# A change to a kernel

A Trainium2 kernel in raw Bass. Each change is traced through the code before it is run; then its result is given, and at the end why.

## The inputs

From the reference program:

~~~python
kernel_name = 'mk_conv_preact_d4_conv_nhwc256_0eda12'
~~~

The reference program's inputs, by name, type and shape:

~~~text
x: float32 [8, 32, 32, 256]
L0_conv_Wq: float32 [256, 256]
L0_conv_Wk: float32 [256, 256]
L0_conv_Wv: float32 [256, 256]
L0_conv_Wo: float32 [256, 256]
L0_conv_ln_g: float32 [32]
L0_conv_ln_b: float32 [32]
L1_conv_W_up: float32 [1024, 256]
L1_conv_conv_w: float32 [512, 1, 4]
L1_conv_conv_b: float32 [512]
L1_conv_Wq: float32 [128, 4, 4]
L1_conv_Wk: float32 [128, 4, 4]
L1_conv_Wv: float32 [128, 4, 4]
L1_conv_W_i: float32 [8, 1536]
L1_conv_b_i: float32 [8]
L1_conv_W_f: float32 [8, 1536]
L1_conv_b_f: float32 [8]
L1_conv_norm_w: float32 [512]
L1_conv_skip: float32 [512]
L1_conv_W_down: float32 [256, 512]
L2_conv_qkv_w: float32 [768, 256]
L2_conv_qkv_b: float32 [768]
L2_conv_proj_w: float32 [256, 256]
L2_conv_proj_b: float32 [256]
L2_conv_rpb: float32 [8, 13, 13]
L3_conv_w_qkv: float32 [768, 256]
L3_conv_w_qn: float32 [32]
L3_conv_w_kn: float32 [32]
L3_conv_w_wp: float32 [16, 256]
L3_conv_b_wp: float32 [16]
L3_conv_w_on: float32 [256]
L3_conv_w_out: float32 [256, 256]
~~~

## The kernel

This version passes the check below. Parts that the changes do not touch are left out, as marked.

~~~python
import concourse.bass as bass
from concourse import mybir
from contextlib import ExitStack
import numpy as np
F32 = mybir.dt.float32
BF16 = mybir.dt.bfloat16
ALU = mybir.AluOpType
ACT = mybir.ActivationFunctionType
AX = mybir.AxisListType
B, SIDE, C = 8, 32, 256
T = SIDE * SIDE
P = 128
NT = T // P
HALVES = C // P
ROWS = P // SIDE
NH = 8
HD = C // NH
BANK = 512
INNER = 512
DH = INNER // NH
IT = INNER // P
TAPS = 4
WIN = 7
NEG = -1.0e30
MASKW = (2 * (NT - 1) * ROWS + ROWS) * SIDE
class Layer:
    def __init__(self, nc, ctx, tag):
        self.nc, self.ctx, self.tag, self.sems = nc, ctx, tag, []
        self.ps = ctx.enter_context(nc.psum_tensor(tag + "_psum", [P, 8 * BANK], F32))
    def sb(self, name, shape, dt=F32):
        return self.ctx.enter_context(self.nc.sbuf_tensor(self.tag + "_" + name, shape, dt))
    def sem(self, name):
        s = self.ctx.enter_context(self.nc.semaphore(self.tag + "_" + name))
        self.sems.append(s)
        return s
    def barrier_and_clear(self):
        nums = sorted(s.num for s in self.sems)
        starts = [n for n in nums if n - 1 not in nums]
        ends = [n + 1 for n in nums if n + 1 not in nums]
        for first, end in zip(starts, ends):
            self.nc.all_engine_barrier(sems_to_clear=range(first, end))
class Chain:
    def __init__(self, sem):
        self.sem, self.n = sem, 0
    def restart(self):
        self.n = 0
    def __call__(self, eng, ins):
        self.n += 1
        ins.then_inc(self.sem, 1)
        eng.wait_ge(self.sem, self.n)
def shape_constants():
    f = np.float32
    c = {}
    tok = np.arange(T)
    part = np.arange(P)
    pr, pc = part // SIDE, part % SIDE
    half = 1.0 / 10000.0 ** np.linspace(0.0, 1.0, HD // 2)
    angle = np.repeat(half, 2).astype(f)
    index = (tok // SIDE + tok % SIDE).astype(f)
    ph = (np.tile(angle, P // HD)[:, None] * index[None, :]).astype(f)
    sign = np.where(part % 2 == 0, -1.0, 1.0)[:, None]
    c["rot_cos"] = np.cos(ph).astype(f)
    c["rot_sin"] = (np.sin(ph) * sign).astype(f)
    decay = np.log(1.0 - 2.0 ** (-2.0 - 5.0 * np.arange(NH) / NH))
    rel = np.arange(MASKW // SIDE) - (NT - 1) * ROWS
    col = np.arange(SIDE)
    d = np.abs(rel[None, :, None] - pr[:, None, None]) + np.abs(col[None, None, :] - pc[:, None, None])
    c["decay"] = np.exp(d[:, None] * decay[None, :, None, None]).reshape(P, NH * MASKW).astype(f)
    line = np.exp(np.abs(col[:, None] - col[None, :])[None] * decay[:, None, None]).sum(-1)
    rowsum = (line[:, :, None] * line[:, None, :]).reshape(NH, T)
    scale = np.repeat(HD ** -0.5 / np.sqrt(rowsum), HD, 0)
    scale = scale.reshape(HALVES, P, T).transpose(1, 0, 2)
    c["rot_cos_q"] = (np.cos(ph)[:, None] * scale).reshape(P, HALVES * T).astype(f)
    c["rot_sin_q"] = ((np.sin(ph) * sign)[:, None] * scale).reshape(P, HALVES * T).astype(f)
    c["group_mean"] = np.kron(np.eye(P // 8), np.full((8, 8), 1.0 / 8.0)).astype(f)
    c["head_mean"] = np.kron(np.eye(P // HD), np.full((HD, HD), 1.0 / HD)).astype(f)
    c["ident"] = np.eye(P, dtype=f)
    c["causal"] = np.where(part[:, None] <= part[None, :], 0.0, NEG).astype(f)
    head = np.arange(NH)
    row = 32 * (head // 2) + head % 2
    c["gate_pick"] = np.zeros((P, 2 * P), f)
    for s in range(4):
        for k in range(2):
            c["gate_pick"][32 * s + NH * (1 - k) + head, k * P + row] = 1.0
    c["row_pick"] = np.zeros((P, 2 * NH), f)
    c["row_pick"][row, head] = c["row_pick"][row, NH + head] = 1.0
    c["minus_pick"] = -c["row_pick"][:, 0:NH]
    c["strip_pick"] = np.kron(np.eye(IT), np.ones((32, 1))).astype(f)
    c["spread"] = np.zeros((P, P), f)
    c["head_sum"] = np.zeros((P, 32), f)
    c["head_ones"] = np.zeros((P, 2 * 32), f)
    for r in range(2):
        c["spread"][r::32, r * DH:(r + 1) * DH] = 1.0
        c["head_sum"][r * DH:(r + 1) * DH, r] = 1.0 / DH
        c["head_ones"][:, r * 32 + r] = 1.0
    inside = neighbours()[2]
    c["window"] = np.where(inside, 0.0, NEG).reshape(9, 16, NKEY)
    c["window"] = np.tile(c["window"].transpose(1, 0, 2).reshape(16, 9 * NKEY), (NH, 1)).astype(f)
    q, k = np.arange(16), np.arange(NKEY)
    dr = (k // KEYS)[None] - (q // TILE)[:, None] - WIN // 2
    dc = (k % KEYS)[None] - (q % TILE)[:, None] - WIN // 2
    inside = (np.abs(dr) <= WIN // 2) & (np.abs(dc) <= WIN // 2)
    c["dist"] = np.tile(np.where(inside, np.sqrt(dr * dr + dc * dc), 0.0), (NH, 1)).astype(f)
    c["outside"] = np.tile(np.where(inside, 0.0, NEG), (1, STEP)).astype(f)
    c["pick"] = np.zeros((P, 64), f)
    c["pick"][q[:, None], (np.arange(4) * 16)[None] + q[:, None]] = 1.0
    return c
# ... lines 108 to 121 left out
def groupnorm(nc, L, g, x_in, xn, bank, b, load=None):
    with nc.Block() as block:
        if load is not None:
            @block.sync
            def _(sp):
                sp.dma_start(x_in[:, :, :], load[b, :, :, :]).then_inc(g.loaded, 16)
        @block.vector
        def _(dve):
            if load is not None:
                dve.wait_ge(g.loaded, 16)
            for hf in range(HALVES):
                for s in range(T // BANK):
                    i = nc.vector.bn_stats(g.stats[:, hf, s, :], x_in[:, hf, s * BANK:(s + 1) * BANK])
            g.v(dve, i)
            for hf in range(HALVES):
                i = nc.vector.bn_aggr(g.mv[:, hf, :], g.stats[:, hf, :, :].rearrange("p s k -> p (s k)"))
            g.v(dve, i)
            g.v(dve, nc.vector.tensor_tensor(g.sq[:, :], g.mv[:, :, 0], g.mv[:, :, 0], ALU.mult))
            nc.vector.tensor_tensor(g.mv[:, :, 1], g.mv[:, :, 1], g.sq[:, :], ALU.add).then_inc(g.chan, 1)
            dve.wait_ge(g.group, 1)
            g.v(dve, nc.vector.tensor_copy(g.gm[:, :], bank[:, 0:2 * HALVES]))
            gm = g.gm[:, :].rearrange("p (h k) -> p h k", k=2)
            g.v(dve, nc.vector.tensor_tensor(g.sq[:, :], gm[:, :, 0], gm[:, :, 0], ALU.mult))
            g.v(dve, nc.vector.tensor_tensor(g.sq[:, :], gm[:, :, 1], g.sq[:, :], ALU.subtract))
            nc.vector.tensor_scalar(g.sq[:, :], g.sq[:, :], 0.0, 1e-5, ALU.max, ALU.add).then_inc(g.var, 1)
            dve.wait_ge(g.sd, 1)
            g.v(dve, nc.vector.reciprocal(g.rstd[:, :], g.root[:, :]))
            g.v(dve, nc.vector.scalar_tensor_tensor(g.shift[:, :], gm[:, :, 0], -1.0, g.rstd[:, :],
                                                    ALU.mult, ALU.mult))
            for hf in range(HALVES):
                i = nc.vector.tensor_scalar(xn[:, hf, :], x_in[:, hf, :], g.rstd[:, hf:hf + 1],
                                            g.shift[:, hf:hf + 1], ALU.mult, ALU.add)
            g.v(dve, i)
        @block.tensor
        def _(pe):
            pe.wait_ge(g.chan, 1)
            nc.tensor.matmul(bank[:, 0:2 * HALVES], g.group_mean[:, :],
                             g.mv[:, :, :].rearrange("p h k -> p (h k)"), start=True, stop=True).then_inc(g.group, 1)
        @block.scalar
        def _(act):
            act.wait_ge(g.var, 1)
            nc.scalar.activation(g.root[:, :], g.sq[:, :], ACT.Sqrt).then_inc(g.sd, 1)
# ... lines 164 to 179 left out
def load_all(nc, L, pairs):
    done = L.sem("weights")
    with nc.Block() as block:
        @block.sync
        def _(sp):
            for n, (dst, src) in enumerate(pairs):
                if n % 2 == 0:
                    sp.dma_start(dst, src).then_inc(done, 16)
            sp.wait_ge(done, 16 * len(pairs))
        @block.scalar
        def _(act):
            for n, (dst, src) in enumerate(pairs):
                if n % 2 == 1:
                    act.dma_start(dst, src).then_inc(done, 16)
# ... lines 194 to 198 left out
    def __init__(self, L, parts=None):
# ... lines 200 to 337 left out
def layer0_order():
    order = [("gn", 0)]
    for b in range(B):
        order += [("q", b, 0), ("k", b, 0)]
        if b > 0:
            order += [("var", b - 1, 0), ("var", b - 1, 1)]
        order += [("q", b, 1), ("k", b, 1), ("v", b, 0), ("v", b, 1)]
        for n in range(QUADS):
            order += [("s", b, n, 0), ("s", b, n, 1)]
            if b > 0 and n in (3, 5):
                order.append(("out", b - 1, n // 2 - 1))
            if b + 1 < B and n == 22:
                order.append(("gn", b + 1))
    order += [("var", B - 1, 0), ("var", B - 1, 1), ("out", B - 1, 0), ("out", B - 1, 1)]
    return order
def layer0(nc, A, x, y):
    with ExitStack() as ctx:
        L = Layer(nc, ctx, "l0")
        PS = L.ps
        ring = Ring(L, layer0_order(), RING, 0, T)
        vstep = Chain(L.sem("vstep"))
        wq = L.sb("wq", [P, HALVES, C])
        wk = L.sb("wk", [P, HALVES, C])
        wv = L.sb("wv", [P, HALVES, C])
        wo = L.sb("wo", [P, HALVES, C])
        cosq = L.sb("rot_cos_q", [P, HALVES, T])
        sinq = L.sb("rot_sin_q", [P, HALVES, T])
        cosk = L.sb("rot_cos_k", [P, T])
        sink = L.sb("rot_sin_k", [P, T])
        decay = L.sb("decay", [P, NH, MASKW])
        head_mean = L.sb("head_mean", [P, P])
        group_mean = L.sb("group_mean", [P, P])
        ln_g = L.sb("ln_g", [P, 1])
        ln_b = L.sb("ln_b", [P, 1])
        ones = L.sb("ones", [P, HD])
        eps = L.sb("eps", [P, 1])
        wmean = L.sb("wv_mean", [P, HALVES, NH])
        stats = L.sb("gn_stats", [P, HALVES, 2, 6])
        mv = L.sb("gn_mean_var", [P, HALVES, 2])
        sqm = L.sb("gn_mean2", [P, HALVES])
        gm = L.sb("gn_group", [P, HALVES, 2])
        negm = L.sb("gn_negmean", [P, HALVES])
        var = L.sb("gn_var", [P, HALVES])
        rstd = L.sb("gn_rstd", [P, HALVES])
        xT = [L.sb(f"xT{s}", [P, HALVES, T]) for s in range(2)]
        xn = L.sb("xn", [P, HALVES, T])
        qk = L.sb("qk", [P, 2 * HALVES, T])
        sw = L.sb("swapped", [P, 2, T])
        V = L.sb("V", [P, NT, C])
        probs = L.sb("probs", [P, 3, 4, BANK])
        sizes = L.sb("sizes", [P, 2, 4, BANK])
        O = L.sb("O", [P, HALVES, T])
        D = L.sb("D", [P, HALVES, T])
        gT = xn
        square = sizes[:, 0, :, :].rearrange("p (h a) n -> p h (a n)", h=HALVES)
        x_loaded = [L.sem("x_loaded0"), L.sem("x_loaded1")]
        gn_stats, gn_mean, gn_var, gn_log, gn_root, xn_ready = (L.sem(n) for n in (
            "gn_stats_ready", "gn_mean_ready", "gn_var_ready", "gn_log_ready", "gn_root_ready", "xn_ready"))
        pstep = Chain(L.sem("pstep"))
        sw_ready, rot_done = L.sem("sw_ready"), L.sem("rot_done")
        sized, weighed, summed = L.sem("sized"), L.sem("weighed"), L.sem("summed")
        o_copied, d_copied, den_ready = L.sem("o_copied"), L.sem("d_copied"), L.sem("den_ready")
        squared, log_ready, inv_ready, y_ready, g_ready = (L.sem(n) for n in (
            "squared", "log_ready", "inv_ready", "y_ready", "g_ready"))
        stored = [L.sem("stored0"), L.sem("stored1")]
        def wview(w):
            return w.rearrange("(k p) n -> p k n", p=P)
        load_all(nc, L, [
            (wq[:, :, :], wview(A["L0_WqT"])), (wk[:, :, :], wview(A["L0_WkT"])),
            (wv[:, :, :], wview(A["L0_WvT"])), (wo[:, :, :], wview(A["L0_WoT"])),
            (group_mean[:, :], A["group_mean"]), (head_mean[:, :], A["head_mean"]),
            (cosq[:, :, :].rearrange("p h n -> p (h n)"), A["rot_cos_q"]),
            (sinq[:, :, :].rearrange("p h n -> p (h n)"), A["rot_sin_q"]),
            (cosk[:, :], A["rot_cos"]), (sink[:, :], A["rot_sin"]),
            (decay[:, 0:4, :].rearrange("p h n -> p (h n)"), A["decay"][:, 0:4 * MASKW]),
            (decay[:, 4:8, :].rearrange("p h n -> p (h n)"), A["decay"][:, 4 * MASKW:8 * MASKW]),
            (ln_g[:, :], A["L0_ln_g"]), (ln_b[:, :], A["L0_ln_b"]),
        ])
        with nc.Block() as block:
            @block.vector
            def _(dve):
                nc.vector.memset(eps[:, :], 1e-5)
                nc.vector.memset(ones[:, :], 1.0)
                heads = wv[:, :, :].rearrange("p k (h d) -> p k h d", d=HD)
                vstep(dve, nc.vector.tensor_reduce(wmean[:, :, :], heads, axis=AX.X, op=ALU.add))
# ... lines 423 to 428 stand in the diff
            return b * QUADS + n, n // (2 * NT), n // NT % 2, n % NT
        with nc.Block() as block:
            @block.sync
            def _(sp):
                for b in range(2):
                    sp.dma_start(xT[b][:, :, :], x[b, :, :, :]).then_inc(x_loaded[b], 16)
                for b in range(B):
                    for m in range(HALVES):
                        ring.is_taken(sp, ("out", b, m))
                        sp.dma_start(y[b, :, m, :], xT[b % 2][:, m, :]).then_inc(stored[b % 2], 16)
                    if b + 2 < B:
                        sp.wait_ge(stored[b % 2], 32 * (b // 2 + 1))
                        sp.dma_start(xT[b % 2][:, :, :], x[b + 2, :, :, :]).then_inc(x_loaded[b % 2], 16)
                for s in range(2):
                    sp.wait_ge(stored[s], 32 * (B // 2))
            @block.tensor
            def _(pe):
                def group_norm(b):
                    pe.wait_ge(gn_stats, b + 1)
                    ring.may_fill(pe, ("gn", b))
                    nc.tensor.matmul(ring.region(("gn", b))[:, 0:2 * HALVES], group_mean[:, :],
                                     mv[:, :, :].rearrange("p h k -> p (h k)"), start=True,
                                     stop=True).then_inc(ring.filled(("gn", b)), 1)
                def unit(name, w):
                    g = name[2]
                    ring.may_fill(pe, name)
                    out = ring.region(name)
                    for n in range(2):
                        i = project(nc, out[:, n * BANK:(n + 1) * BANK], w, xn, g, n * BANK, (n + 1) * BANK)
                    i.then_inc(ring.filled(name), 1)
                def values(b, j):
                    ring.may_fill(pe, ("v", b, j))
                    out = ring.region(("v", b, j))
                    for t in range(4):
                        i = project_tokens(nc, out[:, t * C:(t + 1) * C], xn, wv, 4 * j + t)
                    i.then_inc(ring.filled(("v", b, j)), 1)
                def variance(b, g):
                    pe.wait_ge(squared, HALVES * b + g + 1)
                    ring.may_fill(pe, ("var", b, g))
                    out = ring.region(("var", b, g))
                    for n in range(2):
                        i = nc.tensor.matmul(out[:, n * BANK:(n + 1) * BANK], head_mean[:, :],
                                             square[:, g, n * BANK:(n + 1) * BANK], start=True, stop=True)
                    i.then_inc(ring.filled(("var", b, g)), 1)
                def project_out(b, m):
                    pe.wait_ge(g_ready, HALVES * (b + 1))
                    ring.may_fill(pe, ("out", b, m))
                    out = ring.region(("out", b, m))
                    for n in range(2):
                        i = project(nc, out[:, n * BANK:(n + 1) * BANK], wo, gT, m, n * BANK, (n + 1) * BANK)
                    i.then_inc(ring.filled(("out", b, m)), 1)
                def scores(b, n):
                    N, g, m, J = quad(b, n)
                    if n % (2 * NT) == 0:
                        pe.wait_ge(rot_done, 4 * b + 2 * g + 2)
                    for p in range(2):
                        name = ("s", b, n, p)
                        ring.may_fill(pe, name)
                        out = ring.region(name)
                        for a in range(2):
                            r = (2 * p + a) * HD
                            i = nc.tensor.matmul(out[:, a * BANK:(a + 1) * BANK],
                                                 qk[r:r + HD, HALVES + g, J * P:(J + 1) * P],
                                                 qk[r:r + HD, g, m * BANK:(m + 1) * BANK], start=True, stop=True)
                        i.then_inc(ring.filled(name), 1)
                def weigh(b, n):
                    N, g, m, J = quad(b, n)
                    if n < NT and J % 4 == 0:
                        ring.is_taken(pe, ("v", b, J // 4))
                    if J == 0 and N > 0:
                        pe.wait_ge(o_copied, N // NT)
                    for p in range(2):
                        ring.is_taken(pe, ("s", b, n, p))
                    for a in range(4):
                        h = 4 * g + a
                        i = nc.tensor.matmul(PS[a * HD:(a + 1) * HD, 6 * BANK:7 * BANK], V[:, J, h * HD:(h + 1) * HD],
                                             probs[:, N % 3, a, :], start=(J == 0), stop=(J == NT - 1))
                    i.then_inc(weighed, 1)
                def add_sizes(b, n):
                    N, g, m, J = quad(b, n)
# ... lines 509 to 511 left out
                    for a in range(4):
                        i = nc.tensor.matmul(PS[a * HD:(a + 1) * HD, 7 * BANK:8 * BANK], ones[:, :],
                                             sizes[:, N % 2, a, :], start=(J == 0), stop=(J == NT - 1))
# ... lines 515 to 545 left out
            def _(dve):
# ... lines 547 to 627 left out
            def _(act):
# ... lines 629 to 638 left out
                def size(b, n):
# ... lines 640 to 644 left out
                    nc.scalar.activation(sizes[:, N % 2, :, :], probs[:, N % 3, :, :], ACT.Abs).then_inc(sized, 1)
# ... lines 646 to 692 left out
            def _(pool):
                def group_scale(b):
                    ring.is_taken(pool, ("gn", b))
                    pstep(pool, nc.gpsimd.tensor_tensor(var[:, :], gm[:, :, 0], gm[:, :, 0], ALU.mult))
                    pstep(pool, nc.gpsimd.tensor_tensor(var[:, :], gm[:, :, 1], var[:, :], ALU.subtract))
                    nc.gpsimd.tensor_scalar(var[:, :], var[:, :], 0.0, 1e-5, ALU.max, ALU.add).then_inc(gn_var, 1)
                    pool.wait_ge(gn_root, b + 1)
                    if b > 0:
                        ring.is_full(pool, ("v", b - 1, 1))
                    if b > 1:
                        ring.is_full(pool, ("out", b - 2, 1))
                    for hf in range(HALVES):
                        nc.gpsimd.tensor_scalar(xn[:, hf, :], xT[b % 2][:, hf, :], negm[:, hf:hf + 1], rstd[:, hf:hf + 1],
                                                ALU.add, ALU.mult).then_inc(xn_ready, 1)
                def rotate(b, u, to, sin):
                    U = 4 * b + u
                    pool.wait_ge(sw_ready, U + 1)
                    pstep(pool, nc.gpsimd.tensor_tensor(sw[:, U % 2, :], sw[:, U % 2, :], sin, ALU.mult))
                    ring.is_taken(pool, ("k" if u % 2 else "q", b, u // 2))
                    nc.gpsimd.tensor_tensor(qk[:, to, :], qk[:, to, :], sw[:, U % 2, :], ALU.add).then_inc(rot_done, 1)
                def denominator(b, k):
                    s = slice((k % 2) * BANK, (k % 2 + 1) * BANK)
                    pool.wait_ge(d_copied, 4 * b + k + 1)
                    pstep(pool, nc.gpsimd.tensor_scalar(D[:, k // 2, s], D[:, k // 2, s], 50000.0, 1.0, ALU.min, ALU.max))
                    nc.gpsimd.tensor_tensor(D[:, k // 2, s], D[:, k // 2, s], D[:, k // 2, s], ALU.mult).then_inc(den_ready, 1)
                group_scale(0)
                for b in range(B):
                    rotate(b, 0, 0, sinq[:, 0, :])
                    rotate(b, 1, HALVES, sink[:, :])
                    rotate(b, 2, 1, sinq[:, 1, :])
                    rotate(b, 3, HALVES + 1, sink[:, :])
                    denominator(b, 0)
                    denominator(b, 1)
                    if b + 1 < B:
                        group_scale(b + 1)
                    denominator(b, 2)
                    denominator(b, 3)
# ... lines 730 to 735 left out
def layer1_fill(u, t):
# ... lines 737 to 740 left out
    if t == 0 and u % 2 == 0 and u // 2 + 1 < B:
        names.append(("gn", u // 2 + 1))
# ... lines 743 to 745 left out
def layer1_order():
    order = []
    for u, t in layer1_steps():
        N = u * CHUNKS + t
        order += layer1_fill(u, t)
        if 0 <= N <= LAST:
            order.append(("ud", N))
# ... lines 753 to 755 left out
def layer1(nc, A, x, y, rows_c, rows_e):
    with ExitStack() as ctx:
        L = Layer(nc, ctx, "l1")
# ... lines 759 to 842 left out
        with nc.Block() as block:
            G = 2 * NH
            @block.tensor
            def _(pe):
                for i in range(IT):
                    nc.tensor.matmul(PS[:, i * G:(i + 1) * G], back[:, 0, i, :], gw[:, 0, i, :], start=True, stop=False)
                    nc.tensor.matmul(PS[:, i * G:(i + 1) * G], back[:, 1, i, :], gw[:, 1, i, :], start=False, stop=True)
                for i in range(IT):
                    nc.tensor.matmul(PS[:, (IT + i) * G:(IT + i + 1) * G], back[:, 2, i, :], gw[:, 2, i, :], start=True, stop=True)
                for i in range(IT):
                    m = nc.tensor.matmul(PS[:, BANK + i * P:BANK + (i + 1) * P], back[:, 0, i, :], back[:, 1, i, :],
                                         start=True, stop=True)
                m.then_inc(folded, 1)
            @block.scalar
            def _(act):
                act.wait_ge(folded, 1)
                astep(act, nc.scalar.activation(wq[:, :, :].rearrange("p i n -> p (i n)"), PS[:, BANK:2 * BANK], ACT.Copy,
                                                scale=DH ** -0.5))
            @block.vector
            def _(dve):
                vstep(dve, nc.vector.memset(wg[:, :, :], 0.0))
                dve.wait_ge(folded, 1)
                nc.vector.tensor_copy(wg[:, :, 0:G], PS[:, 0:2 * IT * G].rearrange("p (i n) -> p i n", n=G))
                nc.vector.memset(eps[:, :], ROOT_EPS * 1e-6)
                nc.vector.memset(ones[:, :], 1.0)
                nc.vector.memset(ends[:, :, :], 0.0)
                nc.vector.memset(xm[0][:, :, 0:TAPS - 1], 0.0)
                vstep(dve, nc.vector.memset(v1[:, :, :, :], 0.0))
                for r in range(2):
                    nc.vector.memset(v1[:, :, :, :].rearrange("p s (i r) d -> p s i r d", r=2)[:, :, :, r, DH + r], 1.0)
                heads = wv[:, :, :].rearrange("p i (r d) -> p i r d", r=2)
                vstep(dve, nc.vector.tensor_reduce(wmean[:, :, :], heads, axis=AX.X, op=ALU.add))
                vstep(dve, nc.vector.tensor_scalar(wmean[:, :, :], wmean[:, :, :], 1.0 / DH, 0.0, ALU.mult, ALU.add))
                vstep(dve, nc.vector.tensor_tensor(heads, heads, wmean[:, :, :].unsqueeze(3).to_broadcast([P, IT, 2, DH]),
                                                   ALU.subtract))
# ... lines 878 to 893 left out
        with nc.Block() as block:
            @block.sync
            def _(sp):
# ... lines 897 to 961 left out
            def _(pe):
# ... lines 963 to 1107 left out
            def _(dve):
# ... lines 1109 to 1251 left out
            def _(act):
# ... lines 1253 to 1374 left out
            def _(pool):
# ... lines 1376 to 1433 left out
class Tiles:
# ... lines 1435 to 1456 left out
    def scores(self, nc, pe, N, add=None):
# ... lines 1458 to 1464 left out
        for i in range(STEP):
            _, tr, tc = self.tile(N, i)
# ... lines 1467 to 1481 left out
    def weigh(self, nc, pe, N):
# ... lines 1483 to 1486 left out
        for i in range(STEP):
            _, tr, tc = self.tile(N, i)
# ... lines 1489 to 1536 left out
def layer2_order():
    order = [("gn", 0)] + [("v", 0, j) for j in range(4)] + [("q", 0, 0, g) for g in range(HALVES)]
    order += [("k", 0, u) for u in range(4)]
    for b in range(B):
        for n in range(STEPS):
            if n < 2:
                order.append(("q", b, 1, n))
            if n == 1 and b + 1 < B:
                order.append(("gn", b + 1))
            if n in (3, 4) and b > 0:
                order.append(("out", b - 1, 1, n - 3))
            if b + 1 < B:
                if 4 <= n < 8:
                    order.append(("v", b + 1, n - 4))
                if n in (8, 9):
                    order.append(("q", b + 1, 0, n - 8))
                if 10 <= n < 14:
                    order.append(("k", b + 1, n - 10))
            if n >= 14:
                order.append(("out", b, 0, n - 14))
    return order + [("out", B - 1, 1, 0), ("out", B - 1, 1, 1)]
def layer2(nc, A, x, y, vimg):
    with ExitStack() as ctx:
        L = Layer(nc, ctx, "l2")
# ... lines 1561 to 1586 left out
        with nc.Block() as block:
            @block.vector
            def _(dve):
                nc.vector.tensor_tensor(bias[:, :, :], bias[:, :, :], window[:, :, :], ALU.add)
                vstep(dve, nc.vector.tensor_scalar(qkv_b[:, 0:HALVES], qkv_b[:, 0:HALVES], HD ** -0.5, None, ALU.mult))
            @block.gpsimd
            def _(pool):
                pstep(pool, nc.gpsimd.memset(w.q[:, :, :, :], 0.0))
# ... lines 1595 to 1597 left out
        with nc.Block() as block:
            @block.sync
            def _(sp):
                def load(b):
                    sp.dma_start(norm.x(b)[:, :, :], x[b, :, :, :]).then_inc(norm.loaded[b % 3], 16)
                def store_values(b, j):
                    ring.is_taken(sp, ("v", b, j))
                    dst = vimg[b % 2][j * 2 * P:(j + 1) * 2 * P, :].rearrange("(t p) c -> p t c", t=2)
                    sp.dma_start(dst, vs[:, 2 * j:2 * j + 2, :]).then_inc(w.v_stored, 16)
                def store(b, half):
                    for m in range(HALVES):
                        ring.is_taken(sp, ("out", b, half, m))
                    s = slice(half * BANK, (half + 1) * BANK)
                    sp.dma_start(y[b, :, :, s], norm.x(b)[:, :, s]).then_inc(stored, 16)
                for b in range(3):
                    load(b)
                for j in range(4):
                    store_values(0, j)
                sp.wait_ge(w.v_stored, 64)
                for N in range(w.slots - 3):
                    w.gather(sp, N)
                for b in range(B):
                    for n in range(STEPS):
                        if n == 5 and b > 0:
                            store(b - 1, 1)
                            if b + 2 < B:
                                sp.wait_ge(stored, 32 * b)
                                load(b + 2)
                        if 5 <= n < 9 and b + 1 < B:
                            store_values(b + 1, n - 5)
                        M = b * STEPS + n + w.slots - 3
                        if M < B * STEPS:
                            if M % STEPS == 0:
                                sp.wait_ge(w.v_stored, 64 * (b + 2))
                            w.gather(sp, M)
                    store(b, 0)
                store(B - 1, 1)
                sp.wait_ge(stored, 32 * B)
            @block.tensor
            def _(pe):
# ... lines 1638 to 1703 left out
            def _(dve):
                def to_image(b, u):
                    name = ("k", b, u)
                    ring.is_full(dve, name)
                    g, half = u % 2, u // 2
                    nc.vector.tensor_scalar(keys[b % 2][:, g, half * BANK:(half + 1) * BANK], ring.region(name),
                                            qkv_b[:, HALVES + g:HALVES + g + 1], None, ALU.add).then_inc(ring.took(name), 1)
                def residual(b, half, m):
                    name = ("out", b, half, m)
                    ring.is_full(dve, name)
                    s = slice(half * BANK, (half + 1) * BANK)
                    nc.vector.scalar_tensor_tensor(norm.x(b)[:, m, s], ring.region(name), proj_b[:, m:m + 1],
                                                   norm.x(b)[:, m, s], ALU.add, ALU.add).then_inc(ring.took(name), 1)
                def table(N, i):
                    _, tr, tc = w.tile(N, i)
                    return bias[:, 3 * edge(tr) + edge(tc), :]
                norm.moments(nc, dve, vstep, 0)
                norm.collect(nc, dve, ring, 0)
                for u in range(4):
                    to_image(0, u)
                for N in range(B * STEPS + 2):
                    b, n = N // STEPS, N % STEPS
                    if b < B:
                        w.add_and_low(nc, dve, N, table, 1.0)
                    if 1 <= N < B * STEPS + 1:
                        w.invert(nc, dve, N - 1)
                    if n == 0 and b + 1 < B:
                        norm.moments(nc, dve, vstep, b + 1)
                    if n == 1 and b + 1 < B:
                        norm.collect(nc, dve, ring, b + 1)
                    if n in (3, 4) and 0 < b < B:
                        residual(b - 1, 1, n - 3)
                    if 10 <= n < 14 and b + 1 < B:
                        to_image(b + 1, n - 10)
                    if n >= 14 and b < B:
                        residual(b, 0, n - 14)
                    if N >= 2:
                        w.copy_turned(nc, dve, N - 2)
                for m in range(HALVES):
                    residual(B - 1, 1, m)
            @block.scalar
            def _(act):
# ... lines 1746 to 1793 left out
            def _(pool):
                def apply(b, j):
                    norm.apply(nc, pool, xn, b, j % 2, slice(j // 2 * BANK, (j // 2 + 1) * BANK)).then_inc(xn_ready, 1)
                norm.variance(nc, pool, pstep, ring, 0)
                pool.wait_ge(norm.got_root, 1)
                for j in range(4):
                    apply(0, j)
                for N in range(B * STEPS + 1):
                    b, n = N // STEPS, N % STEPS
                    if N > 0:
                        w.scale(nc, pool, N - 1)
                    if b + 1 < B:
                        if n == 1:
                            norm.variance(nc, pool, pstep, ring, b + 1)
                        if n == 2:
                            pool.wait_ge(norm.got_root, b + 2)
                            for g in range(HALVES):
                                ring.is_full(pool, ("q", b, 1, g))
                        if 2 <= n < 6:
                            apply(b + 1, n - 2)
# ... lines 1814 to 1832 left out
def layer3_order():
    order = [("gn", 0)] + [unit_name(u, -1) for n in range(4, 11) for u in layer3_units(n) if u[0] != "out"]
    order += [("mean", 0, j) for j in range(8)]
    for b in range(B + 1):
        for n in range(STEPS):
            if b < B:
                order += {0: [("vT", b, 0, 0)], 1: [("vT", b, 0, 1), ("vT", b, 1, 0)], 2: [("vT", b, 1, 1)]}.get(n, [])
            if n == 2 and b + 1 < B:
                order.append(("gn", b + 1))
# ... lines 1842 to 1844 left out
            if n == 3 and b > 0:
                order.append(("om", b - 1, 1))
            if n == 11 and b < B:
                order.append(("om", b, 0))
    return order
def layer3(nc, A, x, out, vimg):
    with ExitStack() as ctx:
        L = Layer(nc, ctx, "l3")
# ... lines 1853 to 1895 left out
        o_squared, or_ready, z_ready, added = L.sem("o_squared"), L.sem("or_ready"), L.sem("z_ready"), L.sem("added")
# ... lines 1897 to 1905 left out
        with nc.Block() as block:
            @block.vector
            def _(dve):
                nc.vector.memset(eps4[:, :], 4e-6)
                nc.vector.memset(all_mean[:, :], 1.0 / C)
                vstep(dve, nc.vector.memset(outside[:, :], 0.0))
                nc.vector.tensor_copy(outside[0:16, :], soft[0:16, 0, :])
                nc.vector.tensor_copy(pick[:, :], osq[:, 0, 0:64])
                for s in range(2):
                    nc.vector.memset(keys[s][:, :, :], 0.0)
                vstep(dve, nc.vector.scalar_tensor_tensor(w_qk[:, 0:1], w_qk[:, 0:1], HD ** -0.5 / GAIN, w_qk[:, 1:2],
                                                          ALU.mult, ALU.mult))
            @block.gpsimd
            def _(pool):
                pstep(pool, nc.gpsimd.memset(w.q[:, :, :, :], 0.0))
            @block.sync
            def _(sp):
                sp.wait_ge(pstep.sem, 1)
                for s in range(2):
                    zeros = w.q[:, :, :, :].rearrange("p g t q -> p (g t q)")[:, 0:IMAGE * IMAGE * C // P]
                    sp.dma_start(vimg[s].rearrange("n c -> (n c)").rearrange("(p n) -> p n", p=P), zeros).then_inc(cleared, 16)
                sp.wait_ge(cleared, 32)
# ... lines 1928 to 1932 left out
        with nc.Block() as block:
            @block.sync
            def _(sp):
# ... lines 1936 to 1949 left out
                def store(b, half):
                    sp.wait_ge(added, 4 * b + 2 * half + 2)
# ... lines 1952 to 1981 left out
            def _(pe):
# ... lines 1983 to 2076 left out
            def _(dve):
                def silu(name):
# ... lines 2079 to 2103 left out
                    else:
                        if 4 * b + 2 * name[2] + name[3] >= 2:
                            dve.wait_ge(added, 4 * b + 2 * name[2] + name[3] - 1)
# ... lines 2107 to 2112 left out
                    if kind == "out":
# ... lines 2114 to 2116 left out
                        nc.vector.scalar_tensor_tensor(norm.x(b)[:, m, s], osq[:, m, :], 0.5, norm.x(b)[:, m, s], ALU.mult,
                                                       ALU.add).then_inc(added, 1)
# ... lines 2119 to 2179 left out
            def _(act):
# ... lines 2181 to 2222 left out
                def copy_out(b, half):
                    H = 2 * b + half
                    act.wait_ge(w.weighed, STEPS // 2 * (H + 1))
                    if b > 0:
                        act.wait_ge(added, 4 * b)
# ... lines 2228 to 2296 left out
            def _(pool):
# ... lines 2298 to 2310 left out
                        t = tr * BANDS + tc
                        m = nc.gpsimd.tensor_scalar(soft[:, M % SOFTS, i * NKEY:(i + 1) * NKEY], dist[:, :],
                                                    sharp[:, b % 2, t:t + 1], border[:, b % 2, t:t + 1], ALU.mult, ALU.add)
                    m.then_inc(arg_ready, 1)
                def squares(b, j):
                    at = 8 * b + j
                    if j == 0:
                        pool.wait_ge(wp_ready, 2 * (b + 1))
                    if at >= 3:
                        ring.is_full(pool, ("mean", (at - 3) // 8, (at - 3) % 8))
                    ring.is_taken(pool, (MEANS[j][0], b) + MEANS[j][1:])
                    to = square[:, j % 3, :]
                    if MEANS[j][0] == "k":
                        u = number_of(j)
                        r0 = WIN // 2 + 16 * (u // 2)
                        k = keys[b % 2][:, u % 2, :].rearrange("p (r c) -> p r c", c=IMAGE)[:, r0:r0 + 16, WIN // 2:WIN // 2 + SIDE]
                        nc.gpsimd.tensor_tensor(to.rearrange("p (r c) -> p r c", c=SIDE), k, k, ALU.mult).then_inc(sq_ready, 1)
                    else:
                        q = sq_q[:, number_of(j), :]
                        nc.gpsimd.tensor_tensor(to, q, q, ALU.mult).then_inc(sq_ready, 1)
                def scale_query(b, j):
                    u = number_of(j)
                    half, g = u // 2, u % 2
                    pool.wait_ge(r_ready, 8 * b + j + 1)
                    if b > 0:
                        pool.wait_ge(w.s_ready, STEPS * (b - 1) + STEPS // 2 * (half + 1))
                    for a in range(4):
                        r = slice(a * HD, (a + 1) * HD)
                        i = nc.gpsimd.tensor_tensor(w.q[r, g, half * 32:(half + 1) * 32, a * 16:(a + 1) * 16],
                                                    sq_q[r, u, :].rearrange("p (t q) -> p t q", q=16),
                                                    rec[r, j % 3, :].rearrange("p (t q) -> p t q", q=16), ALU.mult)
                        i.then_inc(q_strip if a < 3 else q_done, 1)
                    pool.wait_ge(q_strip, 3 * (4 * b + u + 1))
                    pool.wait_ge(q_done, 4 * b + u + 1)
                def apply(b):
                    pool.wait_ge(norm.got_root, b + 1)
                    if b > 0:
                        ring.is_full(pool, ("q", b - 1, 1, 1))
                    for j in range(4):
                        norm.apply(nc, pool, xn, b, j % 2, slice(j // 2 * BANK, (j // 2 + 1) * BANK)).then_inc(xn_ready, 1)
                norm.variance(nc, pool, pstep, ring, 0)
                apply(0)
                affine(0)
                for M in range(5):
                    soft_args(M)
                for j in range(8):
                    squares(0, j)
                    if j in (2, 3):
                        pool.wait_ge(sq_ready, j + 1)
                        scale_query(0, j - 2)
                pool.wait_ge(sq_ready, 8)
                scale_query(0, 6)
                scale_query(0, 7)
                for N in range(B * STEPS + 1):
                    b, n = step_of(N)
                    if N > 0:
                        w.scale(nc, pool, N - 1)
                    if b < B:
                        for k in range(*SOFT_PLAN.get(n, (0, 0))):
                            if b * STEPS + k < B * STEPS:
                                soft_args(b * STEPS + k)
                        if n in (0, 1) and b > 0:
                            pool.wait_ge(w.p_ready, N)
                            scale_query(b, 6 + n)
                    if b + 1 < B:
                        if n == 2:
                            norm.variance(nc, pool, pstep, ring, b + 1)
                        if n == 3:
                            apply(b + 1)
                        if n == 7:
                            affine(b + 1)
                        for j in range(*SQUARES_AT.get(n, (0, 0))):
                            squares(b + 1, j)
                        if n in (12, 13):
                            pool.wait_ge(w.p_ready, N)
                            pool.wait_ge(sq_ready, 8 * (b + 1) + SQUARES_AT[n][1])
                            scale_query(b + 1, n - 12)
        L.barrier_and_clear()
def build(nc, A):
    out = nc.dram_tensor("out", (B, P, HALVES, T), F32, kind="ExternalOutput").ap()
    rows_c, rows_e = ([nc.dram_tensor(f"{n}{s}", (NH, BANK), F32, kind="Internal").ap() for s in range(2)] for n in ("rows_c", "rows_e"))
    vimg2 = [nc.dram_tensor(f"v_image{s}", (T, C), F32, kind="Internal").ap() for s in range(2)]
    y0, y1, y2 = (nc.dram_tensor(n, (B, P, HALVES, T), F32, kind="Internal").ap() for n in ("y0", "y1", "y2"))
    layer0(nc, A, A["x"], y0)
    layer1(nc, A, y0, y1, rows_c, rows_e)
    layer2(nc, A, y1, y2, vimg2)
    vimg3 = [nc.dram_tensor(f"v_padded{s}", (IMAGE * IMAGE, C), F32, kind="Internal").ap() for s in range(2)]
    layer3(nc, A, y2, out, vimg3)
def kernel(**inputs):
    import numpy as _np
    import concourse.bacc as _bacc
    from concourse import mybir as _mybir
    from concourse.bass_utils import run_bass_kernel_spmd as _run
    nc = _bacc.Bacc("TRN2", target_bir_lowering=False, num_devices=1)
    i = {k: _np.asarray(v) for k, v in inputs.items()}
    arrays = {"x": i["x"].reshape(B, T, HALVES, P).transpose(0, 3, 2, 1)}
    for n in ("Wq", "Wk", "Wv", "Wo"):
        arrays[f"L0_{n}T"] = i[f"L0_conv_{n}"].T
    for n in ("ln_g", "ln_b"):
        arrays[f"L0_{n}"] = _np.tile(i[f"L0_conv_{n}"], P // HD)[:, None]
    arrays["L1_WupT"] = i["L1_conv_W_up"].T
    arrays["L1_WdownT"] = i["L1_conv_W_down"].T
    fwd = _np.zeros((3, IT, P // 4, 4, P // 4, 4), _np.float32)
    for s, n in enumerate(("Wq", "Wk", "Wv")):
        w = i[f"L1_conv_{n}"].reshape(IT, P // 4, 4, 4)
        for j in range(P // 4):
            fwd[s, :, j, :, j, :] = w[:, j].transpose(0, 2, 1)
    fwd = fwd.reshape(3, IT, P, P)
    arrays["L1_v"] = fwd[2].transpose(1, 0, 2).reshape(P, IT * P)
    arrays["L1_qkvT"] = fwd.transpose(3, 0, 1, 2).reshape(P, 3 * IT * P)
    gw = _np.concatenate([i["L1_conv_W_i"].T, i["L1_conv_W_f"].T], 1).reshape(3 * IT, P, 2 * NH)
    arrays["L1_gate_w"] = gw.transpose(1, 0, 2).reshape(P, 3 * IT * 2 * NH)
    arrays["L1_gate_b"] = _np.concatenate([i["L1_conv_b_i"], i["L1_conv_b_f"], _np.zeros(P - 2 * NH, _np.float32)])[:, None]
    norm_w = _np.zeros((IT, 32, 2, DH), _np.float32)
    for r in range(2):
        norm_w[:, r, r, :] = i["L1_conv_norm_w"].reshape(IT, 2, DH)[:, r]
    arrays["L1_spread_norm"] = norm_w.reshape(P, P)
    arrays["L1_conv_w"] = i["L1_conv_conv_w"].reshape(IT, P, TAPS).transpose(1, 0, 2).reshape(P, IT * TAPS)
    cols = _np.stack([i["L1_conv_conv_b"], i["L1_conv_skip"]])
    arrays["L1_cols"] = cols.reshape(2, IT, P).transpose(2, 0, 1).reshape(P, 2 * IT)
    arrays["L2_WqkvT"] = i["L2_conv_qkv_w"].T
    arrays["L2_WprojT"] = i["L2_conv_proj_w"].T
    arrays["L2_qkv_b"] = i["L2_conv_qkv_b"].reshape(3 * HALVES, P).T
    arrays["L2_proj_b"] = i["L2_conv_proj_b"].reshape(HALVES, P).T
    dr, dc, inside = neighbours()
    rpb = _np.pad(i["L2_conv_rpb"], ((0, 0), (0, 1), (0, 1)))
    rpb = rpb[:, _np.where(inside, dr, 2 * WIN - 1), _np.where(inside, dc, 2 * WIN - 1)]
    arrays["L2_bias"] = rpb.transpose(0, 2, 1, 3).reshape(P, 9 * NKEY)
    arrays["L3_WqkvT"] = i["L3_conv_w_qkv"].T
    arrays["L3_WoutT"] = i["L3_conv_w_out"].T
    arrays["L3_WwpT"] = i["L3_conv_w_wp"].T
    arrays["L3_b_wp"] = i["L3_conv_b_wp"][:, None]
    arrays["L3_w_on"] = i["L3_conv_w_on"].reshape(HALVES, P).T
    arrays["L3_w_qk"] = _np.stack([_np.tile(i["L3_conv_w_qn"], P // HD), _np.tile(i["L3_conv_w_kn"], P // HD)], 1)
    arrays.update(shape_constants())
    arrays = {k: _np.ascontiguousarray(v) for k, v in arrays.items()}
    A = {k: nc.dram_tensor(k, v.shape, _mybir.dt.from_np(v.dtype), kind="ExternalInput").ap() for k, v in arrays.items()}
    build(nc, A)
    r = _run(nc, [arrays], core_ids=[0])
    return r.results[0]["out"].transpose(0, 3, 2, 1).reshape(B, SIDE, SIDE, C)
~~~

## The check

Each version is built for the chip and then run in the instruction-level simulator with its race detector on. The run must end, and the outputs must be finite and agree with the reference within bounds. A version can fail by a data race, a semaphore race, a deadlock, NaN or inf, wrong values, a read of memory that it has not written, or a refusal by the build. The simulator fills memory that was never written with NaN and refuses most reads of bytes that still belong to an earlier tile.

## Change 1, to the kernel above

~~~diff
--- before.py
+++ after.py
@@ -423,6 +423,12 @@
                 vstep(dve, nc.vector.tensor_scalar(wmean[:, :, :], wmean[:, :, :], 1.0 / HD, 0.0, ALU.mult, ALU.add))
                 vstep(dve, nc.vector.tensor_tensor(heads, heads, wmean[:, :, :].unsqueeze(3).to_broadcast([P, HALVES, NH, HD]),
                                                    ALU.subtract))
+        acc_done = L.sem("acc_done")
+        with nc.Block() as block:
+            @block.gpsimd
+            def _(pool):
+                nc.gpsimd.dma_start(sizes[:, 0, 0:2, :], sizes[:, 1, 0:2, :], accum_op=ALU.add).then_inc(acc_done, 16)
+                pool.wait_ge(acc_done, 16)
         L.barrier_and_clear()
         vstep.restart()
         def quad(b, n):
~~~

### Trace

1. The diff has one hunk, placed in `layer0` after the block that centres `wv` and before `L.barrier_and_clear()`.
 - `acc_done = L.sem("acc_done")` adds one semaphore, appended to `L.sems`.
 - A new `nc.Block()` holds one gpsimd program.
 - Its DMA has destination `sizes[:, 0, 0:2, :]`, source `sizes[:, 1, 0:2, :]` and `accum_op=ALU.add`; it increments `acc_done` by 16.
 - `pool.wait_ge(acc_done, 16)` follows. No PSUM bank, ring slot or existing index changes.

2. Shapes. `sizes = L.sb("sizes", [P, 2, 4, BANK])` is F32, 128 partitions by 2 x 4 x 512 elements, or 16384 bytes per partition. Slot 0 is elements 0..2047 and slot 1 is 2048..4095. The destination is elements 0..1023 and the source 2048..3071, 4096 bytes each per partition. They do not overlap, they stay inside the tensor, and dim 0 alone steps partitions. No destination element is named twice. No SBUF is added.

3. Is the instruction legal where it is issued? It is issued from `nc.gpsimd`, and the Trainium skill's DMA page ties per-element accumulate during a DMA to the GpSimd software path. Source and destination are both SBUF and both F32, so there is no PSUM operand and no cast. No refusal follows from these lines.

4. Semaphore arithmetic. `acc_done` starts at 0, and one DMA adds 16. The only wait is for 16, the full count, which by that same page is the value that means all data has landed. Pool therefore leaves the block only after the transfer. `acc_done` is in `L.sems` before `barrier_and_clear` computes `nums`, so the clear covers it, whether its number adjoins the others or forms its own range. The clear comes after the wait that 16 meets, and no later line uses the semaphore. This shows neither a hang nor a semaphore race.

5. Could the DMA race with a neighbour? In the preceding vector block the writes go to `eps`, `ones`, `wmean` and `wv`. `load_all` fills `wq`, `wk`, `wv`, `wo`, the means, the rotations, `decay`, `ln_g` and `ln_b`. None of these is `sizes`. The later writers of `sizes`, such as `size(b, n)` on the scalar engine, stand in the block after `L.barrier_and_clear()`, and Pool reaches that barrier only past its wait of 16. So nothing printed accesses these bytes at the same time as the DMA.

6. Who has written the bytes the DMA reads? An accumulate reads both sides: the source, elements 2048..3071, and the old destination, elements 0..1023. `build` calls `layer0` first, so no earlier layer has run in this program. Within `layer0`, the list passed to `load_all` has 14 pairs and `sizes` is in none of them. The two memsets are on `eps` and `ones`. `square` is only a view of `sizes[:, 0]`, formed in Python, and writes nothing. Lines 423 to 428 are shown by the diff: `wmean` scaling, the `wv` subtraction, the barrier, the restart and `quad`. The read therefore reaches all 128 partitions of two regions that nothing has written, on every schedule.

7. Does the garbage spread? By the check's text the simulator fills such memory with NaN, so the sum written to slot 0 is NaN plus NaN. The first printed refill is `nc.scalar.activation(sizes[:, N % 2, :, :], probs[:, N % 3, :, :], ACT.Abs)`: N = 0 rewrites all of slot 0, N = 1 all of slot 1, and a middle N = 64 or the last N = 255 again a whole slot. `add_sizes` reads `sizes[:, N % 2, a, :]`, the slot filled for that N; its waits are in lines left out, which the change does not touch. A poisoned output is thus unlikely, because the NaN would be overwritten before use. The fault lies in the accumulating read itself, not in the final values, so F is unsupported.

8. Weighing. Engine, shapes, count, clear and barriers all close. The open fault is the DMA's read of `sizes[:, 1, 0:2, :]`, together with the old `sizes[:, 0, 0:2, :]`, ahead of any writer. It is certain and is met before the main block starts. The check names a read of memory not written as a failure. The same event could be reported as a NaN on the way, a close second. A pass remains possible only if the simulator lets DMA traffic over unwritten bytes go by unchecked, since the result is later overwritten. The forecast is a stop at the added DMA for reading never-written memory.

Verdict before the run: it reads memory that it has not written, or goes out of bounds (chance of passing: 9 in 100).

### Result

The version read memory that it had not written, or went out of bounds.

~~~text
RuntimeError: Attempt to read data for sbuf tensor l0_sizes (id: 36) accessed memory that's uninitialized
~~~

## Trying a fix

Step 6 found this fault: the message names `l0_sizes`, and the added `accum_op=ALU.add` DMA reads both `sizes[:, 1, 0:2, :]` and the old `sizes[:, 0, 0:2, :]` before any writer. A repair must seed both regions and complete that write first.

~~~diff
--- before.py
+++ after.py
@@ -425,7 +425,10 @@
                                                    ALU.subtract))
         acc_done = L.sem("acc_done")
+        acc_seeded = L.sem("acc_seeded")
         with nc.Block() as block:
             @block.gpsimd
             def _(pool):
+                nc.gpsimd.memset(sizes[:, :, 0:2, :], 0.0).then_inc(acc_seeded, 1)
+                pool.wait_ge(acc_seeded, 1)
                 nc.gpsimd.dma_start(sizes[:, 0, 0:2, :], sizes[:, 1, 0:2, :], accum_op=ALU.add).then_inc(acc_done, 16)
                 pool.wait_ge(acc_done, 16)
~~~

The memset covers elements 0..1023 and 2048..3071 on all partitions, exactly what the DMA reads, and Pool issues the DMA only once `acc_seeded` is 1. The transfer then adds zero to zero, and 16 still closes it before the barrier. One more semaphore is the new cost; it is in `L.sems` and is cleared with the rest. A semaphore shortage or an unseen limit on the accumulating DMA remains possible but unlikely. Chance of passing: 92 in 100.

The patched version stopped with an error in the simulator.

~~~text
RuntimeError: Attempt to update semaphore #132 l3_q_strip but it's being used by a software dma
~~~

### A second try, on top of the first

The first fault is gone: nothing about `l0_sizes` is reported, and another fault that it hid now shows in layer 3. The message says that semaphore #132, now `l3_q_strip`, belongs to a software DMA. The only printed gpsimd DMA is the added one, which increments `acc_done`. `L.sem` enters that semaphore in the `ExitStack` of `layer0`, so its number is given back when `layer0` ends. Likely `layer3` receives the same number for `q_strip`, which Pool's `scale_query` increments by 1 from `tensor_tensor`. Clearing the value has evidently not ended the DMA's claim. The line `acc_done = L.sem("acc_done")` sets this off. One repair is to keep the number reserved through all four layers: `build` can hold it and pass it to `layer0`, while appending it to `L.sems` keeps its clear. Moving `q_strip` alone could hand the number to another compute semaphore.

~~~diff
--- before.py
+++ after.py
@@ -351,5 +351,5 @@
     order += [("var", B - 1, 0), ("var", B - 1, 1), ("out", B - 1, 0), ("out", B - 1, 1)]
     return order
-def layer0(nc, A, x, y):
+def layer0(nc, A, x, y, acc_done):
     with ExitStack() as ctx:
         L = Layer(nc, ctx, "l0")
@@ -424,5 +424,5 @@
                 vstep(dve, nc.vector.tensor_tensor(heads, heads, wmean[:, :, :].unsqueeze(3).to_broadcast([P, HALVES, NH, HD]),
                                                    ALU.subtract))
-        acc_done = L.sem("acc_done")
+        L.sems.append(acc_done)
         acc_seeded = L.sem("acc_seeded")
         with nc.Block() as block:
@@ -2401,9 +2401,10 @@
     vimg2 = [nc.dram_tensor(f"v_image{s}", (T, C), F32, kind="Internal").ap() for s in range(2)]
     y0, y1, y2 = (nc.dram_tensor(n, (B, P, HALVES, T), F32, kind="Internal").ap() for n in ("y0", "y1", "y2"))
-    layer0(nc, A, A["x"], y0)
-    layer1(nc, A, y0, y1, rows_c, rows_e)
-    layer2(nc, A, y1, y2, vimg2)
     vimg3 = [nc.dram_tensor(f"v_padded{s}", (IMAGE * IMAGE, C), F32, kind="Internal").ap() for s in range(2)]
-    layer3(nc, A, y2, out, vimg3)
+    with nc.semaphore("l0_acc_done") as acc_done:
+        layer0(nc, A, A["x"], y0, acc_done)
+        layer1(nc, A, y0, y1, rows_c, rows_e)
+        layer2(nc, A, y1, y2, vimg2)
+        layer3(nc, A, y2, out, vimg3)
 def kernel(**inputs):
     import numpy as _np
~~~

`acc_done` stays allocated until `layer3` has been built, so no compute semaphore can take its number. Its single increment of 16, the wait and the clears in `layer0` stay as they were. Every layer now has one number fewer to draw on, and the numbers shift by one; a shortage in the largest layer is the main risk. A rule of the simulator on clearing a software DMA's semaphore seems unlikely to bite, since that clear already ran. Chance of passing: 87 in 100.

The patched version passed the check.

The pass, in the simulator and not on a chip, confirms both mends together: the `memset` before the DMA, and the number held until `layer3` is built. That #132 was `acc_done` stays a guess, since most of `layer3` is left out. "Every layer now has one number fewer" is wrong for `layer0`, where the held semaphore replaces its own. The added DMA is kept, and its sum is now of zeros.

## Why change 1 failed

Two rules decide the case. The first is the check's own: a version can fail by a read of memory that it has not written, and an accumulating DMA also reads its old destination. Before the change, no printed line read `sizes` ahead of the main block.

The second shows in the first try's run: the simulator refuses a compute instruction's update of a semaphore that it still counts as being used by a software DMA. `barrier_and_clear` resets the value; if #132 was the number of `acc_done`, as is likely, this does not free the number for compute use. The Trainium skill's DMA page likewise asks for a semaphore dedicated to the DMA. Before the change, the printed DMAs were issued from `sync` and `scalar`, so handing numbers from layer to layer met no such refusal.

On a chip the unseeded sum would be of leftover bytes. `size(b, n)` writes a whole slot of `sizes` before `add_sizes` is meant to read it, so for that first fault likely only the checker objects; the waits between them are left out.

The trace in hindsight. The forecast was right about the first stop, and step 6 decided it by finding no writer of `sizes` ahead of the DMA. The sizes in step 2, the 14 load pairs in step 6 and the N from 0 to 255 in step 7 agree with the code. The result settles step 8's doubt: the simulator does check DMA traffic over unwritten bytes, and it reported the read rather than a NaN.

A second fault went unseen. Step 4 followed `acc_done` as a Python name up to its clear and did not ask who receives its number once `layer0` ends. Step 8 then counted the clear among the points that close, and named the read as the only open fault; both were wrong. Curing the read alone did not pass; the patched version also keeps that number reserved. Step 7's claim that the bad sum would be overwritten before use rests on waits left out.

To carry over. When a DMA with `accum_op` is added, list the writers of both its source and its destination before it, since an accumulate reads its old destination too. When a DMA is issued from `gpsimd`, also follow its semaphore's number past the scope that frees it: no compute instruction may update that number while the DMA's claim on it stands, and clearing the value does not end that claim.
